# A change to a kernel

A Trainium2 kernel in raw Bass. Each change is traced through the code before it is run; then its result is given, and at the end why.

## The inputs

From the reference program:

~~~python
kernel_name = 'mk_seq_preln_d2_jaxref_r8_1d0784'
~~~

The reference program's inputs, by name, type and shape:

~~~text
L0_attn_x: float32 [2, 1024, 128]
L0_attn_Wq: float32 [128, 128]
L0_attn_Wk: float32 [128, 128]
L0_attn_Wv: float32 [128, 128]
L0_attn_Wo: float32 [128, 128]
L0_attn_W_gamma: float32 [16]
L0_attn_b_gamma: float32 [16]
L0_attn_W_lambda: float32 [16]
L0_attn_b_lambda: float32 [16]
L0_ffn_router_w: float32 [16, 128]
L0_ffn_bias: float32 [16]
L0_ffn_gate_w: float32 [16, 128, 128]
L0_ffn_up_w: float32 [16, 128, 128]
L0_ffn_down_w: float32 [16, 128, 128]
L0_ffn_sh_gate_w: float32 [128, 256]
L0_ffn_sh_up_w: float32 [128, 256]
L0_ffn_sh_down_w: float32 [256, 128]
L1_attn_A: float32 [128, 128]
L1_attn_B: float32 [128, 128]
L1_attn_C: float32 [128, 128]
L1_attn_gamma: float32 [128]
L1_attn_beta: float32 [128]
L1_ffn_q_w: float32 [128, 128]
L1_ffn_q_b: float32 [128]
L1_ffn_k_w: float32 [128, 64]
L1_ffn_k_b: float32 [64]
L1_ffn_v_w: float32 [128, 64]
L1_ffn_v_b: float32 [64]
L1_ffn_o_w: float32 [128, 128]
L1_ffn_o_b: float32 [128]
L1_ffn_router_w: float32 [128, 8]
L1_ffn_router_b: float32 [8]
L1_ffn_w1: float32 [8, 128, 256]
L1_ffn_b1: float32 [8, 256]
L1_ffn_w2: float32 [8, 256, 128]
L1_ffn_b2: float32 [8, 128]
~~~

## The kernel

This version passes the check below. Parts that the changes do not touch are left out, as marked.

~~~python
from contextlib import ExitStack
import concourse.bass as bass
from concourse import mybir
F32 = mybir.dt.float32
I32 = mybir.dt.int32
F16 = mybir.dt.float16
BF16 = mybir.dt.bfloat16
ALU = mybir.AluOpType
ACT = mybir.ActivationFunctionType
AX = mybir.AxisListType.X
B, T, D = 2, 1024, 128
P = 128
NT = B * T // P
TB = T // P
CH = 512
# ... lines 16 to 18 left out
WR = 4
SEG = 256
SEGS = T // SEG
H3, KPH = 16, 4
LAT = H3 * KPH
E1, TOPK = 8, 2
HG = 4
NHG = H3 // HG
# ... lines 27 to 29 left out
FIRST = "first"
class Chain:
    def __init__(self, eng, sem, base=0):
        self.eng, self.sem, self.base, self.n = eng, sem, base, 0
# ... lines 34 to 65 left out
MOMENTS = 3 + RSQRT
# ... lines 67 to 69 left out
def layer_norm(nc, link, dst, src, stats, small, done, n=NT):
    for i in range(n):
        ins = nc.vector.bn_stats(stats[:, i, :], src[:, i, :])
    link(ins)
    ln_moments(nc, link, stats, small)
    for i in range(n):
        nc.vector.tensor_scalar(dst[:, i, :], src[:, i, :], small[:, 0, i:i + 1], small[:, 1, i:i + 1],
                                ALU.subtract, ALU.mult).then_inc(done, 1)
# ... lines 78 to 80 left out
def build(nc, a, out):
    ctx = ExitStack()
    with ctx:
        def sb(name, shape, dt=F32):
            return ctx.enter_context(nc.sbuf_tensor(name, shape, dt))
        def sem(name):
            return ctx.enter_context(nc.semaphore(name))
        banks = ctx.enter_context(nc.psum_tensor("banks", [P, 8, 512], F32))
        ps = [banks[:, i, :] for i in range(8)]
        m = {
# ... lines 91 to 96 stand in the diff
            gated_recurrence(nc, own, a, m, g, ps)
        with ExitStack() as both:
            m["wt"] = both.enter_context(nc.sbuf_tensor("wt", [P, WR, 3, D], F32))
            m["comb"] = both.enter_context(nc.sbuf_tensor("comb", [P, NT, E0], F32))
            with ExitStack() as own:
                grouped_experts(nc, own, a, m, ps)
            with ExitStack() as own:
                gelu_recurrence(nc, own, a, m, ps)
        with ExitStack() as own:
            attention_experts(nc, own, a, m, ps, out)
def scoped(nc, own):
    def sb(name, shape, dt=F32):
        return own.enter_context(nc.sbuf_tensor(name, shape, dt))
    def sem(name):
        return own.enter_context(nc.semaphore(name))
    return sb, sem
def gated_recurrence(nc, own, a, m, g, ps):
    sb, sem = scoped(nc, own)
    x, xn, xT, stats, small, ident = (m[k] for k in ("x", "xn", "xT", "stats", "small", "ident"))
# ... lines 116 to 132 left out
    dve, xn_done, xT_ps, xT_done = sem("a_dve"), sem("a_xn"), sem("a_xT_ps"), sem("a_xT")
# ... lines 134 to 139 left out
    def spread(gate):
        return gate.rearrange("p i (h o) -> p (i h) o", o=1).broadcast_to([P, NT * H1, DK])
    with nc.Block() as block:
        @block.sync
        def _(sp):
# ... lines 145 to 147 left out
            for k, name in enumerate(("W_gamma", "b_gamma", "W_lambda", "b_lambda")):
                src = a[name].rearrange("(o h) -> o h", o=1)
                sp.dma_start(par[:, k, :], src.broadcast_to([P, H1])).then_inc(ld_p, 16)
        @block.scalar
        def _(act):
# ... lines 153 to 155 left out
            wo = a["WoT"].rearrange("(h j) e -> h j e", j=DK)
# ... lines 157 to 313 left out
def turn_tiles(nc, eng, ps, src, ident, ready, turned, first=0):
# ... lines 315 to 318 left out
    sb, sem = scoped(nc, own)
    x, xn, xT, stats, small, ident = (m[k] for k in ("x", "xn", "xT", "stats", "small", "ident"))
# ... lines 321 to 323 left out
    bias = sb("b_bias", [P, E0])
# ... lines 325 to 332 left out
    ld_c, ld_s, ld_w = sem("b_ld_c"), sem("b_ld_s"), [sem(f"b_ld_w{j}") for j in range(WR)]
    dve, xn_done, xT_ps, xT_done = sem("b_dve"), sem("b_xn"), sem("b_xT_ps"), sem("b_xT")
# ... lines 335 to 489 left out
def gelu_recurrence(nc, own, a, m, ps):
    sb, sem = scoped(nc, own)
    x, xn, xT, stats, small, ident = (m[k] for k in ("x", "xn", "xT", "stats", "small", "ident"))
# ... lines 493 to 531 left out
    def chunks(engine, begin, turn, end):
# ... lines 533 to 538 left out
        with engine.Fori(0, ROUNDS - 1) as r:
            turn(SEGS - 1, r, "finished")
        turn(SEGS - 1, ROUNDS - 1, None)
    with nc.Block() as block:
        @block.sync
        def _(sp):
            for k, name in enumerate(("AT", "BT", "CT")):
# ... lines 546 to 551 stand in the diff
                    for j in range(WR):
                        sp.wait_ge(down_ps, c * (4 * E0) + f * (4 * WR) + 4 * (j + 1))
                        sp.dma_start(wt[:, j].rearrange("p m c -> p (m c)"),
                                     w[j, bass.ds(f, 1)].rearrange("o r c -> r (o c)")).then_inc(ld_w[j], 16)
        @block.scalar
        def _(act):
            nc.scalar.preload_act_table(ACT.Gelu)
            def begin(c):
                act.wait_ge(nxT_ps, c + 1)
                nc.scalar.copy(nxT[:, :, 0:SEG], ps[0][:].rearrange("p (b t) -> p b t", b=B)).then_inc(nxT_done, 1)
            def turn(c, r, beside):
                steps = c * SEG + r * RING
                tiles = c * (4 * E0) + r * (4 * WR)
                for s in range(RING):
# ... lines 566 to 569 left out
                    nc.scalar.activation(h1[:, s, :], z, ACT.Gelu, scale=1.0 / ZSCALE).then_inc(h1_done, 1)
                    nc.scalar.activation(hf[:, s, :], z, ACT.Gelu, scale=1.0 / ZSCALE).then_inc(hf_done, 1)
# ... lines 572 to 678 left out
        def _(ve):
# ... lines 680 to 726 left out
            def finished_step(s, r):
                before = r * (2 * (MOMENTS + 1))
                for k, (stats_at, norm_at) in enumerate(((F_STATS, F_NORM), (F_STATS2, F_NORM2))):
# ... lines 730 to 736 left out
                    if stats_at <= s < stats_at + 4:
                        ins = nc.vector.bn_stats(stats4[:, s - stats_at, :], src(s - stats_at))
                        if s == stats_at + 3:
                            ins.then_inc(fm, 1)
                    elif stats_at + 4 <= s < norm_at:
                        step = s - stats_at - 4
# ... lines 743 to 767 left out
            for i in range(4):
                ins = nc.vector.bn_stats(stats4[:, i, :], tiles[i])
# ... lines 770 to 772 left out
            for i in range(4):
                ins = nc.vector.tensor_scalar(yn[:, i, :], tiles[i], small4[:, 0, i:i + 1], small4[:, 1, i:i + 1],
# ... lines 775 to 781 left out
def attention_experts(nc, own, a, m, ps, out):
    sb, sem = scoped(nc, own)
    e = {
# ... lines 785 to 789 left out
        "rb": sb("e_rb", [P, E1]),
        "ld_c": sem("e_ld_c"), "ld_w": [sem("e_ld_w0"), sem("e_ld_w1")],
    }
    with ExitStack() as inner:
        attention(nc, inner, a, m, ps, e)
    gelu_experts(nc, own, a, m, ps, e, out)
PARTS = 3
# ... lines 797 to 810 stand in the diff
    for h in range(H3):
        for t, parts in enumerate(TERMS):
            for side in range(2):
# ... lines 814 to 889 stand in the diff
                c = CHUNKS[q]
                act.wait_ge(xT_ps, 4 * q + 4)
                nc.scalar.copy(xT[:, CH * c:CH * c + CH], ps[c][:]).then_inc(xT_done, 1)
            def q_and_k(q):
# ... lines 894 to 939 stand in the diff
            for c in range(NC):
                act.wait_ge(mla_ps, c + 1)
                nc.scalar.activation(mla[:, CH * c:CH * c + CH], ps[4 + c][:], ACT.Identity, bias=col[:, 1:2]).then_inc(fin, 1)
# ... lines 943 to 959 stand in the diff
                for k in range(PARTS):
                    nc.gpsimd.tensor_copy(part[:, k, at], qk[:, at]).then_inc(split_b, 1)
                    if k < PARTS - 1:
# ... lines 963 to 989 stand in the diff
                c = CHUNKS[q]
                for i in range(4 * c, 4 * c + 4):
                    if i in NORMED:
                        pe.wait_ge(xn_done, NORMED.index(i) + 1)
                    nc.tensor.transpose(ps[c][:, P * (i % 4):P * (i % 4) + P], xn[:, i, :], ident[:]).then_inc(xT_ps, 1)
            def q_and_k(q):
                c = CHUNKS[q]
                pe.wait_ge(xT_done, q + 1)
# ... lines 998 to 1004 stand in the diff
                turn(q)
                q_and_k(q)
            for i in range(NT):
# ... lines 1008 to 1143 stand in the diff
                pe.wait_ge(aoT_done, c + 1)
                nc.tensor.matmul(ps[4 + c][:], wo[:], aoT[:, CH * c:CH * c + CH], start=True, stop=True).then_inc(mla_ps, 1)
# ... lines 1146 to 1152 stand in the diff
            ln_moments(nc, link, stats[:, 0:len(NORMED)], small[:, :, 0:len(NORMED)])
            for q, i in enumerate(NORMED):
                nc.vector.tensor_scalar(xn[:, i, :], x[:, i, :], small[:, 0, q:q + 1], small[:, 1, q:q + 1],
                                        ALU.subtract, ALU.mult).then_inc(xn_done, 1)
            for c in range(NC // B):
                ve.wait_ge(qk_done, CHUNKS.index(c) + 1)
                at = slice(CH * c, CH * c + CH)
                for k in range(PARTS):
                    nc.vector.tensor_copy(part[:, k, at], qk[:, at]).then_inc(split, 1)
# ... lines 1162 to 1235 stand in the diff
    mla, wt, b1, b2, rw, rb = (e[k] for k in ("mla", "wt", "b1", "b2", "rw", "rb"))
    ld_c, ld_w = e["ld_c"], e["ld_w"]
    b1e = sb("e_b1e", [P, 2, 2])
    rank = sb("e_rank", [P, NT, E1 * E1])
    rk = sb("e_rk", [P, NT, E1])
    pr = sb("e_pr", [P, NT, E1])
    tot = sb("e_tot", [P, NT])
# ... lines 1243 to 1245 left out
    dve, logit, arg, ex_done, comb_done = (sem("e_" + n) for n in ("dve", "logit", "arg", "ex", "comb"))
    cT_ps, cT_done, b_ps, b_in, h_ps, act_done, y_ps, acc_done = (
        sem("e_" + n) for n in ("cT_ps", "cT", "b_ps", "b_in", "h", "act", "y", "acc"))
    with nc.Block() as block:
# ... lines 1250 to 1263 left out
        def _(act):
# ... lines 1265 to 1271 left out
            def expert(n, k, turned=None):
                nc.scalar.copy(b1e[:, k], b1[:, bass.ds(n * 2, 2)]).then_inc(b_cur, 1)
                act.wait_ge(b_cur, n + 1)
                for c in range(NC):
                    act.wait_ge(y_ps, n * NC + (c + 1))
                    for h in range(2):
                        act.wait_ge(h_ps, n * (2 * NC) + (2 * c + h + 1))
                        nc.scalar.activation(act_[:, c % 2, h, :], ps[2 * (c % 2) + h][:], ACT.Gelu,
                                             bias=b1e[:, k, h:h + 1]).then_inc(act_done, 1)
# ... lines 1281 to 1288 left out
        def _(pe):
            pe.wait_ge(ld_c, 64)
            for i in range(NT):
                mm = nc.tensor.matmul(ps[6][:, E1 * i:E1 * i + E1], mla[:, P * i:P * i + P], rw[:], start=True, stop=True)
# ... lines 1293 to 1344 left out
        def _(ve):
# ... lines 1346 to 1369 left out
            def expert(n, last=False):
                for c in range(NC):
                    ve.wait_ge(y_ps, n * NC + (c + 3))
                    for i in range(4 * c, 4 * c + 4):
                        ins = nc.vector.scalar_tensor_tensor(out=x[:, i, :], in0=ps[4 + c % 2][:, P * (i % 4):P * (i % 4) + P],
# ... lines 1375 to 1377 left out
                    if last:
# ... lines 1379 to 1381 left out
                        nc.vector.tensor_tensor(xs, xs, ps[6 + c % 2][:], ALU.add).then_inc(b_in, 1)
# ... lines 1383 to 1385 left out
def kernel(**inputs):
# ... lines 1387 to 1391 left out
    arrays = {
        "x": i["L0_attn_x"],
        "WqT": i["L0_attn_Wq"].T, "WkT": i["L0_attn_Wk"].T, "WvT": i["L0_attn_Wv"].T, "WoT": i["L0_attn_Wo"].T,
        "W_gamma": i["L0_attn_W_gamma"], "b_gamma": i["L0_attn_b_gamma"],
        "W_lambda": i["L0_attn_W_lambda"], "b_lambda": i["L0_attn_b_lambda"],
        "ident": np.eye(128, dtype=np.float32),
        "AT": i["L1_attn_A"].T, "BT": i["L1_attn_B"].T, "CT": i["L1_attn_C"].T,
        "gamma": i["L1_attn_gamma"], "beta": i["L1_attn_beta"],
        "wqk": np.concatenate([i["L1_ffn_q_w"].reshape(128, 16, 8)[:, :, :4].reshape(128, 64), i["L1_ffn_k_w"]], axis=1),
# ... lines 1401 to 1408 stand in the diff
        "router0": i["L0_ffn_router_w"].T, "bias0": i["L0_ffn_bias"],
        "moe0": np.concatenate([
            np.concatenate([i["L0_ffn_gate_w"], i["L0_ffn_sh_gate_w"].reshape(128, 2, 128).transpose(1, 0, 2)]),
            np.concatenate([i["L0_ffn_up_w"], i["L0_ffn_sh_up_w"].reshape(128, 2, 128).transpose(1, 0, 2)]),
            np.concatenate([i["L0_ffn_down_w"], i["L0_ffn_sh_down_w"].reshape(2, 128, 128)])], axis=2),
    }
    arrays = {k: np.ascontiguousarray(v) for k, v in arrays.items()}
# ... lines 1416 to 1422 left out
~~~

## The check

Each version is built for the chip and then run in the instruction-level simulator with its race detector on. The run must end, and the outputs must be finite and agree with the reference within bounds. A version can fail by a data race, a semaphore race, a deadlock, NaN or inf, wrong values, a read of memory that it has not written, or a refusal by the build. The simulator fills memory that was never written with NaN and refuses most reads of bytes that still belong to an earlier tile.

## Change 1, to the kernel above

~~~diff
--- before.py
+++ after.py
@@ -91,6 +91,11 @@
             "x": sb("x", [P, NT, D]), "xn": sb("xn", [P, NT, D]), "xT": sb("xT", [P, B * T]),
             "stats": sb("stats", [P, NT, 6]), "small": sb("small", [P, 4, NT]),
             "ident": sb("ident", [P, P]), "banks": banks,
+        }
+        m["att"] = {
+            "wqk": sb("d_wqk", [P, P]), "wv": sb("d_wv", [P, LAT]), "wo": sb("d_wo", [LAT, D]), "col": sb("d_col", [P, 3]),
+            "vb": sb("d_vb", [P, LAT]), "sel": sb("d_sel", [P, NHG, 2, PARTS, P], BF16), "idb": sb("d_idb", [P, P], BF16),
+            "ld_c": sem("d_ldc"),
         }
         g = {"ld_x": [sem(f"ld_x{i}") for i in range(NC)], "ld_id": sem("ld_id")}
         with ExitStack() as own:
@@ -546,6 +551,13 @@
                 sp.dma_start(wABC[:, k, :], a[name]).then_inc(ld_a, 16)
             for k, name in enumerate(("gamma", "beta")):
                 sp.dma_start(gb[:, k, :], a[name].rearrange("(o e) -> o e", o=1).broadcast_to([P, D])).then_inc(ld_a, 16)
+            att = m["att"]
+            for dst, name in (("wqk", "wqk"), ("wv", "wv1"), ("wo", "wo1"), ("idb", "identb")):
+                sp.dma_start(att[dst][:], a[name]).then_inc(att["ld_c"], 16)
+            for k, name in enumerate(("bqk", "ob1", "rows")):
+                sp.dma_start(att["col"][:, k:k + 1], a[name].rearrange("(p o) -> p o", o=1)).then_inc(att["ld_c"], 16)
+            sp.dma_start(att["vb"][:], a["vb1"].rearrange("(o e) -> o e", o=1).broadcast_to([P, LAT])).then_inc(att["ld_c"], 16)
+            sp.dma_start(att["sel"][:].rearrange("p g s k c -> p (g s k c)"), a["sel"]).then_inc(att["ld_c"], 16)
             w = a["moe0"][0:E0].rearrange("(f k) r c -> k f r c", k=WR)
             with nc.sync.Fori(0, SEGS - 1) as c:
                 with nc.sync.Fori(0, E0 // WR) as f:
@@ -797,14 +809,17 @@
 TERMS = ((0, 0), (0, 1), (1, 0), (1, 1), (0, 2), (2, 0))
 MAX_ROW = len(TERMS) * KPH
 GROUPS = B * NHG
-UNITS = HG * TB
-AHEAD = 8
-PIECES = 4
-PIECE = T // PIECES
-NM = 1 + 2 * PARTS
+HALVES = 2 * GROUPS
+UNITS = 16
+ALL_UNITS = HALVES * UNITS
+LAG = 20
+PV_LAG = 3
+NE = 16
+EXP_BANKS = 3
+NM = 2 + 2 * PARTS
+ATT_LOADS = 16 * 9
 TURN_AT = 6
-MAX_AT = UNITS - 2
-READ = 2 * PIECES
+T_END = ALL_UNITS + LAG + TURN_AT
 def selections():
     import numpy as np
     sel = np.zeros((2, H3, KPH, NHG, 2, PARTS, HG, 32), np.float32)
@@ -814,76 +829,88 @@
                 for k in range(KPH):
                     sel[side, h, k, h // HG, side, parts[side], h % HG, t * KPH + k] = 1
     return sel.reshape(P, NHG * 2 * PARTS * P)
+SPREADS = [(n, side, h) for n in range(GROUPS) for side in (1, 0) for h in range(2)]
+def half_of(unit):
+    g, u = unit // UNITS, unit % UNITS
+    return g, g // 2, g % 2, u
+def pair_uses():
+    maxima, turns, n = {}, {}, 0
+    for t in range(T_END):
+        if t < ALL_UNITS:
+            maxima[t] = n
+            n += 1
+        g = (t - LAG - UNITS - TURN_AT) / UNITS
+        if g >= 0 and g == int(g):
+            turns[int(g)] = n
+            n += 1
+    turns[HALVES - 1] = n
+    return maxima, turns
+def slot_uses():
+    spreads, rows, exps, n = {}, {}, {}, 0
+    for i in range(4):
+        spreads[i] = n
+        n += 1
+    for t in range(ALL_UNITS + LAG):
+        i = spread_at(t)
+        if i:
+            spreads[i] = n
+            n += 1
+        unit = t - LAG
+        if unit >= 0:
+            for j in range(2):
+                exps[2 * unit + j] = n
+                n += 1
+        if unit >= -1 and (unit + 1) % UNITS == 0 and unit + 1 < ALL_UNITS:
+            rows[(unit + 1) // UNITS] = n
+            n += 1
+    return spreads, rows, exps
+def spread_at(t):
+    i = 4 + t if t < LAG else 4 + LAG + (t - LAG) // 2 if (t - LAG) % 2 == 0 else 0
+    return i if i < len(SPREADS) else 0
 def attention(nc, own, a, m, ps, e):
     sb, sem = scoped(nc, own)
     x, xn, xT, stats, small, ident = (m[k] for k in ("x", "xn", "xT", "stats", "small", "ident"))
     banks, mla = m["banks"], e["mla"]
+    wqk, wv, wo, col, vb, sel, idb = (m["att"][k] for k in ("wqk", "wv", "wo", "col", "vb", "sel", "idb"))
+    ld_c = m["att"]["ld_c"]
     NORMED = seg_tiles(SEGS - 1)
     CHUNKS = (0, 2, 1, 3)
     assert not [i for i in NORMED if i // 4 in CHUNKS[:2]]
-    wqk = sb("d_wqk", [P, P])
-    wv = sb("d_wv", [P, LAT])
-    wo = sb("d_wo", [LAT, D])
-    col = sb("d_col", [P, 3 + HG])
-    vb = sb("d_vb", [P, LAT])
-    sel = sb("d_sel", [P, NHG, 2, PARTS, P], BF16)
-    idb = sb("d_idb", [P, P], BF16)
     qk = sb("d_qk", [P, B * T])
     part = sb("d_part", [P, PARTS, B * T], BF16)
     vall = sb("d_vall", [P, GROUPS, TB, HG, KPH])
     vs = sb("d_vs", [P, 2, TB, HG, 32])
     rows = sb("d_rows", [P, 2, GROUPS, T], BF16)
-    km = sb("d_km", [P, 2, HG, T], BF16)
-    qh = sb("d_qh", [P, 2, HG, T], BF16)
-    qm = sb("d_qm", [P, 2, T], BF16)
-    mx = sb("d_mx", [P, 2, TB, HG])
-    mtop = sb("d_mtop", [P, TB, HG])
-    mrow = sb("d_mrow", [P, TB, HG, 32], BF16)
-    NE = 2 * HG
-    ex = sb("d_ex", [P, NE, T])
-    ot = sb("d_ot", [P, T])
-    rs = sb("d_rs", [P, TB, HG])
+    qm = sb("d_qm", [P, 2, CH], BF16)
+    mx = sb("d_mx", [P, 2, 2, 4, HG])
+    mtop = sb("d_mtop", [P, 2, 4, HG])
+    mrow = sb("d_mrow", [P, 2, 4, HG, 32], BF16)
+    ex = sb("d_ex", [P, NE, CH])
+    ot = sb("d_ot", [P, 2, CH])
+    rs = sb("d_rs", [P, 4, HG])
     ao = sb("d_ao", [P, NT, LAT])
     aoT = xT[0:LAT]
-    ld_c, dve, xn_done, xT_ps, xT_done = (sem("d_" + n) for n in ("ldc", "dve", "xn", "xT_ps", "xT"))
+    dve, xn_done, xT_ps, xT_done = (sem("d_" + n) for n in ("dve", "xn", "xT_ps", "xT"))
     qk_ps, qk_done, split, v_ps, v_done, hs_in = (sem("d_" + n) for n in ("qk_ps", "qk", "split", "v_ps", "v", "hs"))
     split_b, rest_b = sem("d_split_b"), sem("d_rest_b")
-    r_ps, r_out, km_done, qh_done, vs_done = (sem("d_" + n) for n in ("r_ps", "r_out", "km", "qh", "vs"))
-    s_ps, s_max, qm_ps, qm_out = (sem("d_" + n) for n in ("s_ps", "smax", "qm_ps", "qm_out"))
-    e_ps, e_done, pv, ot_done, ot_ps, ao_done = (sem("d_" + n) for n in ("e_ps", "e", "pv", "ot", "ot_ps", "ao"))
-    aoT_ps, aoT_done, mla_ps, fin = (sem("d_" + n) for n in ("aoT_ps", "aoT", "mla_ps", "fin"))
-    ready, mdve, rs_done = sem("d_ready"), sem("d_mdve"), sem("d_rs")
-    aov = ao[:].rearrange("p (b s) (g c) -> p b g s c", b=B, g=NHG)
-    SPREADS = [(n, side, h) for n in range(GROUPS) for side in (1, 0) for h in range(2)]
-    def bank_of(i):
-        return ps[2 + i % 6]
-    def groups(engine, body):
-        body(0, 0, False, 2)
-        body(1, 1, FIRST, 2)
-        with engine.Fori(1, GROUPS // 2 - 1) as f:
-            for k in range(2):
-                body(f * 2 + k, k, True, 2)
-        body(GROUPS - 2, 0, True, 1)
-        body(GROUPS - 1, 1, True, 0)
+    vs_done, ready, mtop_done, mrow_done, rs_done = (sem("d_" + n) for n in ("vs", "ready", "mtop", "mrow", "rs"))
+    pair_ps, pair_out, slot_ps, slot_out = (sem("d_" + n) for n in ("pair_ps", "pair_out", "slot_ps", "slot_out"))
+    pv, ot_done, aoT_ps, aoT_done, mla_ps, fin = (sem("d_" + n) for n in ("pv", "ot", "aoT_ps", "aoT", "mla_ps", "fin"))
+    MAXIMA, TURNS = pair_uses()
+    SPREAD, QROWS, EXPS = slot_uses()
+    def slot(n):
+        return ps[4 + n % EXP_BANKS]
+    def pair(n):
+        return 2 * (n % 2)
     with nc.Block() as block:
         @block.sync
         def _(sp):
-            sp.dma_start(wqk[:], a["wqk"]).then_inc(ld_c, 16)
-            sp.dma_start(wv[:], a["wv1"]).then_inc(ld_c, 16)
-            sp.dma_start(wo[:], a["wo1"]).then_inc(ld_c, 16)
-            sp.dma_start(col[:, 0:1], a["bqk"].rearrange("(p o) -> p o", o=1)).then_inc(ld_c, 16)
-            sp.dma_start(col[:, 1:2], a["ob1"].rearrange("(p o) -> p o", o=1)).then_inc(ld_c, 16)
-            sp.dma_start(col[:, 2:3 + HG], a["rows"]).then_inc(ld_c, 16)
-            sp.dma_start(vb[:], a["vb1"].rearrange("(o e) -> o e", o=1).broadcast_to([P, LAT])).then_inc(ld_c, 16)
-            sp.dma_start(sel[:].rearrange("p g s k c -> p (g s k c)"), a["sel"]).then_inc(ld_c, 16)
-            sp.dma_start(idb[:], a["identb"]).then_inc(ld_c, 16)
             w = a["moe1"].rearrange("(f k) r c -> k f r c", k=2)
             for k in range(2):
                 sp.dma_start(e["wt"][:, k].rearrange("p m c -> p (m c)"), w[k, 0]).then_inc(e["ld_w"][k], 16)
             for dst, src in ((e["rw"][:], a["router1"]), (e["b1"][:], a["b1T"]), (e["b2"][:], a["b2"]),
                              (e["rb"][:], a["rb1"].rearrange("(o e) -> o e", o=1).broadcast_to([P, E1]))):
                 sp.dma_start(dst, src).then_inc(e["ld_c"], 16)
-        LOADS = 16 * 9
         @block.scalar
         def _(act):
             def turned(q):
@@ -894,46 +921,50 @@
                 c = CHUNKS[q]
                 act.wait_ge(qk_ps, q + 1)
                 nc.scalar.activation(qk[:, CH * c:CH * c + CH], ps[4 + c][:], ACT.Identity, bias=col[:, 0:1]).then_inc(qk_done, 1)
+            act.wait_ge(ld_c, ATT_LOADS)
             turned(0)
             turned(1)
-            act.wait_ge(ld_c, LOADS)
             q_and_k(0)
             q_and_k(1)
             for q in (2, 3):
                 turned(q)
                 q_and_k(q)
             nc.scalar.preload_act_table(ACT.Exp)
-            for i, (n, side, h) in enumerate(SPREADS):
-                act.wait_ge(r_ps, i + 1)
+            def spread(i):
+                n, side, h = SPREADS[i]
+                act.wait_ge(slot_ps, SPREAD[i] + 1)
                 dst = rows[:, side, n, CH * h:CH * h + CH]
                 if side:
-                    nc.scalar.activation(dst, bank_of(i)[:], ACT.Identity, bias=col[:, 2:3]).then_inc(r_out, 1)
+                    nc.scalar.activation(dst, slot(SPREAD[i])[:], ACT.Identity, bias=col[:, 2:3]).then_inc(slot_out, 1)
                 else:
-                    nc.scalar.copy(dst, bank_of(i)[:]).then_inc(r_out, 1)
-            def q_rows(n, k, h):
-                act.wait_ge(qm_ps, n * 2 + (h + 1))
-                nc.scalar.copy(qm[:, k, CH * h:CH * h + CH], ps[h][:]).then_inc(qm_out, 1)
-            def take_outputs(n, h):
-                act.wait_ge(pv, n * (TB * PIECES) + (READ + (TB - 1) * PIECES + 2 * (h + 1)))
-                nc.scalar.copy(ot[:, CH * h:CH * h + CH], ps[6 + h][:]).then_inc(ot_done, 1)
-            def group(n, k, before, after):
-                for u in range(UNITS):
-                    if after and u >= MAX_AT:
-                        q_rows(n + 1, 1 - k, u - MAX_AT)
-                    act.wait_ge(e_ps, n * UNITS + (u + 1))
-                    if u % HG == 0:
-                        act.wait_ge(pv, n * (TB * PIECES) + ((u // HG - 2) * PIECES + PIECES + READ))
-                    nc.scalar.activation(ex[:, u % NE, :], banks[:, 2 + 2 * (u % 2):4 + 2 * (u % 2), :].rearrange("p k c -> p (k c)"),
-                                         ACT.Exp, scale=0.5).then_inc(e_done, 1)
-                    if before and u in (2, 3):
-                        if before is not FIRST:
-                            act.wait_ge(ot_ps, n * 2 + (u - 5))
-                        take_outputs(n - 1, u - 2)
-            for h in range(2):
-                q_rows(0, 0, h)
-            groups(nc.scalar, group)
-            for h in range(2):
-                take_outputs(GROUPS - 1, h)
+                    nc.scalar.copy(dst, slot(SPREAD[i])[:]).then_inc(slot_out, 1)
+            def q_rows(g):
+                act.wait_ge(slot_ps, QROWS[g] + 1)
+                nc.scalar.copy(qm[:, g % 2, :], slot(QROWS[g])[:]).then_inc(slot_out, 1)
+            def exponent(op):
+                act.wait_ge(slot_ps, EXPS[op] + 1)
+                if op % HG == 0 and op >= NE:
+                    act.wait_ge(pv, op // HG - NE // HG + 1)
+                nc.scalar.activation(ex[:, op % NE, :], slot(EXPS[op])[:], ACT.Exp, scale=0.5).then_inc(slot_out, 1)
+            def take_outputs(g):
+                act.wait_ge(pv, TB * g + TB)
+                if g >= 2:
+                    act.wait_ge(pair_ps, TURNS[g - 2] + 1)
+                nc.scalar.copy(ot[:, g % 2, :], ps[7][:]).then_inc(ot_done, 1)
+            for i in range(4):
+                spread(i)
+            for t in range(ALL_UNITS + LAG):
+                if spread_at(t):
+                    spread(spread_at(t))
+                unit = t - LAG
+                if unit >= 0:
+                    exponent(2 * unit)
+                    exponent(2 * unit + 1)
+                    if unit % UNITS == PV_LAG and unit >= UNITS:
+                        take_outputs(unit // UNITS - 1)
+                if unit >= -1 and (unit + 1) % UNITS == 0 and unit + 1 < ALL_UNITS:
+                    q_rows((unit + 1) // UNITS)
+            take_outputs(HALVES - 1)
             for c in range(NC):
                 act.wait_ge(aoT_ps, 4 * c + 4)
                 nc.scalar.copy(aoT[:, CH * c:CH * c + CH], ps[c][0:LAT, :]).then_inc(aoT_done, 1)
@@ -943,17 +974,7 @@
         @block.gpsimd
         def _(pool):
             nc.gpsimd.memset(vs[:], 1.0).then_inc(vs_done, 1)
-            nc.gpsimd.memset(mrow[:].rearrange("p s h c -> p (s h c)"), 0.0).then_inc(ready, 1)
-            pool.wait_ge(xn_done, len(NORMED))
-            lastv = lambda t: t[:].rearrange("p (b c q) d -> p c b q d", b=B, q=SEG // P)[:, SEGS - 1]
-            nc.gpsimd.tensor_tensor(lastv(x), lastv(x), lastv(xn), ALU.add).then_inc(hs_in, 1)
-            def one_head_rows(dst, side, n, done):
-                for hh in range(HG):
-                    src = rows[:, side, bass.ds(n, 1), :].rearrange("p o t -> p (o t)")
-                    nc.gpsimd.tensor_tensor(dst[:, hh, :], src, col[:, 3 + hh:4 + hh].broadcast_to([P, T]), ALU.mult).then_inc(done, 1)
-            def values_of(n, k):
-                src = vall[:, bass.ds(n, 1)].rearrange("p o s h k -> p (o s) h k")
-                nc.gpsimd.tensor_copy(vs[:, k, :, :, 0:KPH], src).then_inc(vs_done, 1)
+            nc.gpsimd.memset(mrow[:].rearrange("p k s h c -> p (k s h c)"), 0.0).then_inc(ready, 1)
             for c in range(NC // B, NC):
                 pool.wait_ge(qk_done, CHUNKS.index(c) + 1)
                 at = slice(CH * c, CH * c + CH)
@@ -963,27 +984,33 @@
                         pool.wait_ge(split_b, PARTS * (c - NC // B) + k + 1)
                         nc.gpsimd.tensor_tensor(qk[:, at], qk[:, at], part[:, k, at], ALU.subtract).then_inc(rest_b, 1)
                         pool.wait_ge(rest_b, (PARTS - 1) * (c - NC // B) + k + 1)
-            pool.wait_ge(ld_c, LOADS)
-            pool.wait_ge(r_out, 4)
-            one_head_rows(km[:, 0], 1, 0, km_done)
-            pool.wait_ge(r_out, 8)
-            one_head_rows(qh[:, 1], 0, 1, qh_done)
+            pool.wait_ge(xn_done, len(NORMED))
+            lastv = lambda t: t[:].rearrange("p (b c q) d -> p c b q d", b=B, q=SEG // P)[:, SEGS - 1]
+            nc.gpsimd.tensor_tensor(lastv(x), lastv(x), lastv(xn), ALU.add).then_inc(hs_in, 1)
+            def values_of(n):
+                if n >= 2:
+                    pool.wait_ge(pv, 2 * TB * (n - 1))
+                nc.gpsimd.tensor_copy(vs[:, n % 2, :, :, 0:KPH], vall[:, n]).then_inc(vs_done, 1)
+            def maxima_to_rows(g):
+                part_of = lambda p: mrow[:, g % 2, :, :, MAX_ROW + p]
+                top = mtop[:, g % 2]
+                pool.wait_ge(mtop_done, g + 1)
+                if g >= 2:
+                    pool.wait_ge(slot_ps, QROWS[g - 2] + 1)
+                nc.gpsimd.tensor_scalar(top, top, -1.0, None, ALU.mult).then_inc(mrow_done, 1)
+                for p in range(PARTS):
+                    pool.wait_ge(mrow_done, NM * g + 2 * p + 1)
+                    nc.gpsimd.tensor_copy(part_of(p), top).then_inc(mrow_done, 1)
+                    if p < PARTS - 1:
+                        pool.wait_ge(mrow_done, NM * g + 2 * p + 2)
+                        nc.gpsimd.tensor_tensor(top, top, part_of(p), ALU.subtract).then_inc(mrow_done, 1)
             pool.wait_ge(v_done, B)
             pool.wait_ge(vs_done, 1)
-            values_of(0, 0)
-            def group(n, k, more):
-                if more:
-                    pool.wait_ge(s_ps, n * (2 * UNITS) + 2 * UNITS)
-                    one_head_rows(qh[:, k], 0, n + 2, qh_done)
-                pool.wait_ge(e_ps, n * UNITS + 1)
-                one_head_rows(km[:, 1 - k], 1, n + 1, km_done)
-                pool.wait_ge(pv, n * (TB * PIECES) + (READ + 1))
-                values_of(n + 1, 1 - k)
-            pool.wait_ge(r_out, len(SPREADS))
-            with nc.gpsimd.Fori(0, GROUPS // 2 - 1) as f:
-                for k in range(2):
-                    group(f * 2 + k, k, True)
-            group(GROUPS - 2, 0, False)
+            pool.wait_ge(ready, 1)
+            for g in range(HALVES):
+                if g % 2 == 0:
+                    values_of(g // 2)
+                maxima_to_rows(g)
         @block.tensor
         def _(pe):
             def turn(q):
@@ -998,7 +1025,7 @@
                 nc.tensor.matmul(ps[4 + c][:], wqk[:], xT[:, CH * c:CH * c + CH], start=True, stop=True).then_inc(qk_ps, 1)
             turn(0)
             turn(1)
-            pe.wait_ge(ld_c, LOADS)
+            pe.wait_ge(ld_c, ATT_LOADS)
             q_and_k(0)
             q_and_k(1)
             for q in (2, 3):
@@ -1008,136 +1035,102 @@
                 nc.tensor.matmul(ps[i // 8][:, LAT * (i % 8):LAT * (i % 8) + LAT], xT[:, P * i:P * i + P], wv[:],
                                  start=True, stop=True).then_inc(v_ps, 1)
             pe.wait_ge(qk_done, NC)
+            def take_slot(n):
+                if n >= EXP_BANKS:
+                    pe.wait_ge(slot_out, n - EXP_BANKS + 1)
+            def take_pair(n):
+                if n >= 2:
+                    pe.wait_ge(pair_out, n - 1)
             def spread(i):
                 n, side, h = SPREADS[i]
                 c = (n // NHG) * T + CH * h
-                if i >= 6:
-                    pe.wait_ge(r_out, i - 5)
+                take_slot(SPREAD[i])
                 if SPREADS[i - 1][0] == NHG - 1 and n == NHG:
                     pe.wait_ge(split_b, PARTS * NC // B)
                 for k in range(PARTS):
                     if i < 4:
                         pe.wait_ge(split, PARTS * (c // CH) + k + 1)
-                    mm = nc.tensor.matmul(bank_of(i)[:], sel[:, n % NHG, side, k, :], part[:, k, c:c + CH],
+                    mm = nc.tensor.matmul(slot(SPREAD[i])[:], sel[:, n % NHG, side, k, :], part[:, k, c:c + CH],
                                           start=(k == 0), stop=(k == PARTS - 1))
-                mm.then_inc(r_ps, 1)
-            def scores(n, k, u, h, seen=None):
-                if seen is None and n is not FIRST:
-                    seen = n * (2 * UNITS) + (2 * u + h - 1)
-                if seen is not None:
-                    pe.wait_ge(s_max, seen)
-                nc.tensor.matmul(ps[h][:], qh[:, k, u % HG, P * (u // HG):P * (u // HG) + P],
-                                 rows[:, 1, bass.ds(0 if n is FIRST else n, 1), CH * h:CH * h + CH].rearrange("p o t -> p (o t)"),
-                                 start=True, stop=True).then_inc(s_ps, 1)
-            def scores_beside(n, k, u, after, h, seen=None):
-                if u + AHEAD < UNITS:
-                    if after >= 1:
-                        scores(n + 1, 1 - k, u + AHEAD, h, seen)
-                elif after >= 2:
-                    if u + AHEAD == UNITS and h == 0:
-                        pe.wait_ge(qh_done, n * HG + 3 * HG)
-                    scores(n + 2, k, u + AHEAD - UNITS, h, seen)
-            def q_and_max(n, h, seen):
-                pe.wait_ge(mdve, n * NM + NM)
-                pe.wait_ge(s_max, seen)
-                nc.tensor.matmul(ps[h][:], idb[:], rows[:, 0, bass.ds(n, 1), CH * h:CH * h + CH].rearrange("p o t -> p (o t)"),
+                mm.then_inc(slot_ps, 1)
+            def scores(unit):
+                g, n, qh, u = half_of(unit)
+                tile, heads, kh = u // 4, u // 2 % 2, u % 2
+                use = MAXIMA[unit]
+                take_pair(use)
+                if u == 0 and qh == 0:
+                    pe.wait_ge(slot_out, SPREAD[4 * n + 3] + 1)
+                at = CH * qh + P * tile
+                for j in range(2):
+                    r = 32 * (2 * heads + j)
+                    mm = nc.tensor.matmul(ps[pair(use) + j][:], rows[r:r + 32, 0, n, at:at + P],
+                                          rows[r:r + 32, 1, n, CH * kh:CH * kh + CH], start=True, stop=True,
+                                          tile_position=(r, 0))
+                mm.then_inc(pair_ps, 1)
+            def q_and_max(g):
+                pe.wait_ge(mrow_done, NM * g + NM)
+                take_slot(QROWS[g])
+                out = slot(QROWS[g])
+                nc.tensor.matmul(out[:], idb[:], rows[:, 0, g // 2, CH * (g % 2):CH * (g % 2) + CH],
                                  start=True, stop=False, skip_group_check=True)
                 for i in range(4):
-                    mm = nc.tensor.matmul(ps[h][:, P * i:P * i + P], mrow[:, 4 * h + i].rearrange("p h c -> p (h c)"), idb[:],
+                    mm = nc.tensor.matmul(out[:, P * i:P * i + P], mrow[:, g % 2, i].rearrange("p h c -> p (h c)"), idb[:],
                                           start=False, stop=True, skip_group_check=True)
-                mm.then_inc(qm_ps, 1)
-            def weights(n, k, u, before):
-                tt, hh = u // HG, u % HG
-                if u >= 2 or before:
-                    pe.wait_ge(e_done, n * UNITS + (u - 1))
-                for h in range(2):
-                    mm = nc.tensor.matmul(ps[2 + 2 * (u % 2) + h][:], km[:, k, hh, P * tt:P * tt + P],
-                                          qm[:, k, CH * h:CH * h + CH], start=True, stop=True)
-                mm.then_inc(e_ps, 1)
-            def values(n, k, v):
-                tt, piece = v // PIECES, v % PIECES
-                if piece == 0:
-                    pe.wait_ge(e_done, n * UNITS + HG * (tt + 1))
-                c = PIECE * piece
-                for hh in range(HG):
-                    mm = nc.tensor.matmul(ps[6 + c // CH][32 * hh:32 * hh + 32, c % CH:c % CH + PIECE], vs[:, k, tt, hh, :],
-                                          ex[:, (HG * tt + hh) % NE, c:c + PIECE],
-                                          start=(tt == 0 and c % CH == 0), stop=(tt == TB - 1),
-                                          tile_position=(0, 32 * hh), skip_group_check=True)
+                mm.then_inc(slot_ps, 1)
+            def weights(unit):
+                g, n, qh, u = half_of(unit)
+                at = P * (u // 2)
+                if u == 0:
+                    pe.wait_ge(slot_out, QROWS[g] + 1)
+                for j in range(2):
+                    r = 32 * (2 * (u % 2) + j)
+                    use = EXPS[2 * unit + j]
+                    take_slot(use)
+                    nc.tensor.matmul(slot(use)[:], rows[r:r + 32, 1, n, at:at + P], qm[r:r + 32, g % 2, :],
+                                     start=True, stop=True, tile_position=(r, 0)).then_inc(slot_ps, 1)
+            def values(k):
+                g, tt = k // TB, k % TB
+                n = g // 2
+                pe.wait_ge(slot_out, EXPS[HG * k + HG - 1] + 1)
+                if tt == 0:
+                    pe.wait_ge(vs_done, n + 2)
+                    if g:
+                        pe.wait_ge(ot_done, g)
+                for piece in range(2):
+                    c = 256 * piece
+                    for hh in range(HG):
+                        mm = nc.tensor.matmul(ps[7][32 * hh:32 * hh + 32, c:c + 256], vs[:, n % 2, tt, hh, :],
+                                              ex[:, (HG * k + hh) % NE, c:c + 256], start=(tt == 0 and piece == 0),
+                                              stop=(tt == TB - 1), tile_position=(0, 32 * hh), skip_group_check=True)
                 mm.then_inc(pv, 1)
-            def values_beside(n, k, u, before):
-                if u < PIECES:
-                    if before:
-                        values(n - 1, 1 - k, UNITS - PIECES + u)
-                    return
-                if u == PIECES:
-                    pe.wait_ge(vs_done, n + 2)
-                if before and u in (PIECES, PIECES + 2):
-                    pe.wait_ge(ot_done, n * 2 - 1 + (u - PIECES) // 2)
-                values(n, k, u - PIECES)
-            def turn_outputs(n, h, seen):
-                pe.wait_ge(ot_done, n * 2 + (h + 1))
-                pe.wait_ge(s_max, seen)
-                for i in range(TB // 2):
-                    mm = nc.tensor.transpose(ps[h][:, P * i:P * i + P], ot[:, CH * h + P * i:CH * h + P * i + P], ident[:])
-                mm.then_inc(ot_ps, 1)
-            def group(n, k, before, after):
-                for u in range(UNITS):
-                    if u == 0:
-                        pe.wait_ge(qm_out, n * 2 + 2)
-                        pe.wait_ge(km_done, n * HG + HG)
-                    turns = before and TURN_AT <= u < TURN_AT + 2
-                    if not turns and not (after and u >= MAX_AT):
-                        scores_beside(n, k, u, after, 0)
-                        weights(n, k, u, before)
-                        scores_beside(n, k, u, after, 1)
-                        values_beside(n, k, u, before)
-                        continue
-                    at = u - (TURN_AT if turns else MAX_AT)
-                    if after == 2 or (after and u + AHEAD < UNITS):
-                        seen = n * (2 * UNITS) + (2 * UNITS + 2 * (u + AHEAD))
-                    else:
-                        seen = GROUPS * 2 * UNITS
-                    if at == 0:
-                        scores_beside(n, k, u, after, 1, seen)
-                    if turns:
-                        turn_outputs(n - 1, at, seen if at == 0 else seen - 1)
-                    else:
-                        q_and_max(n + 1, at, seen if at == 0 else seen - 1)
-                    weights(n, k, u, before)
-                    if at == 1:
-                        scores_beside(n, k, u, after, 0, seen)
-                    values_beside(n, k, u, before)
-                    if turns:
-                        pe.wait_ge(ao_done, n * 2 + (at - 1))
-                    else:
-                        pe.wait_ge(qm_out, n * 2 + (3 + at))
-                    scores_beside(n, k, u, after, at, seen)
+            def turn_outputs(g):
+                use = TURNS[g]
+                pe.wait_ge(ot_done, g + 1)
+                take_pair(use)
+                for i in range(4):
+                    mm = nc.tensor.transpose(ps[pair(use)][:, P * i:P * i + P], ot[:, g % 2, P * i:P * i + P], ident[:])
+                mm.then_inc(pair_ps, 1)
             for i in range(4):
                 spread(i)
-            pe.wait_ge(qh_done, HG)
             pe.wait_ge(v_done, B)
-            done = 4
-            for u in range(UNITS):
-                for h in range(2):
-                    scores(FIRST if u == 0 else 0, 0, u, h)
-                while done < len(SPREADS) and done < 4 + (u + 1):
-                    spread(done)
-                    done += 1
-            pe.wait_ge(qh_done, 2 * HG)
-            pe.wait_ge(ready, 1)
-            for u in range(AHEAD):
-                for h in range(2):
-                    scores(1, 1, u, h)
-            for h in range(2):
-                q_and_max(0, h, 2 * (UNITS + AHEAD))
-            pe.wait_ge(r_out, len(SPREADS))
-            groups(nc.tensor, group)
-            for v in range(UNITS - PIECES, UNITS):
-                values(GROUPS - 1, 1, v)
-            for h in range(2):
-                turn_outputs(GROUPS - 1, h, GROUPS * 2 * UNITS)
-            pe.wait_ge(ao_done, GROUPS * 2)
+            for t in range(T_END):
+                unit = t - LAG
+                if t < ALL_UNITS:
+                    scores(t)
+                if spread_at(t):
+                    spread(spread_at(t))
+                if 0 <= unit < ALL_UNITS:
+                    weights(unit)
+                if unit >= -1 and (unit + 1) % UNITS == 0 and unit + 1 < ALL_UNITS:
+                    q_and_max((unit + 1) // UNITS)
+                done = unit - PV_LAG
+                if done >= 0 and done % 2 == 1 and done < ALL_UNITS:
+                    values(done // 2)
+                g = (unit - UNITS - TURN_AT) / UNITS
+                if g >= 0 and g == int(g):
+                    turn_outputs(int(g))
+            turn_outputs(HALVES - 1)
+            pe.wait_ge(pair_out, TURNS[HALVES - 1] + 1)
             for i in range(NT):
                 nc.tensor.transpose(ps[i // 4][0:LAT, P * (i % 4):P * (i % 4) + P], ao[:, i, :], ident[:]).then_inc(aoT_ps, 1)
             for c in range(NC):
@@ -1146,7 +1139,6 @@
         @block.vector
         def _(ve):
             link = Chain(ve, dve)
-            nc.vector.memset(rs[:], 0.0).then_inc(pv, READ)
             for q, i in enumerate(NORMED):
                 ins = nc.vector.bn_stats(stats[:, q, :], x[:, i, :])
             link(ins)
@@ -1162,74 +1154,47 @@
                     if k < PARTS - 1:
                         ve.wait_ge(split, PARTS * c + k + 1)
                         link(nc.vector.tensor_tensor(qk[:, at], qk[:, at], part[:, k, at], ALU.subtract))
-                if c == 1:
-                    ve.wait_ge(ld_c, LOADS)
-                    for b in range(B):
-                        ve.wait_ge(v_ps, NT)
-                        nc.vector.tensor_tensor(vall[:, NHG * b:NHG * b + NHG].rearrange("p g s h k -> p s g (h k)"),
-                                                ps[b][:].rearrange("p (s g e) -> p s g e", s=TB, g=NHG),
-                                                vb[:].rearrange("p (o g e) -> p o g e", o=1, g=NHG).broadcast_to([P, TB, NHG, HG * KPH]),
-                                                ALU.add).then_inc(v_done, 1)
-                    ve.wait_ge(r_out, 4)
-                    for hh in range(HG):
-                        nc.vector.tensor_scalar(qh[:, 0, hh, :], rows[:, 0, 0, :], col[:, 3 + hh:4 + hh], None,
-                                                ALU.mult).then_inc(qh_done, 1)
-            def maximum(n, u, h, place):
-                ve.wait_ge(s_ps, n * (2 * UNITS) + (2 * u + place + 1))
-                nc.vector.tensor_reduce(mx[:, h, u // HG, u % HG:u % HG + 1], ps[h][:], AX, ALU.max).then_inc(s_max, 1)
-            def maximum_beside(n, u, after, h, place):
-                if u + AHEAD < UNITS:
-                    if after >= 1:
-                        maximum(n + 1, u + AHEAD, h, place)
-                elif after >= 2:
-                    maximum(n + 2, u + AHEAD - UNITS, h, place)
-            def maxima_to_rows(n, step):
-                part_of = lambda p: mrow[:, :, :, MAX_ROW + p]
-                if step == 0:
-                    ve.wait_ge(s_max, n * (2 * UNITS) + 2 * UNITS)
-                    ins = nc.vector.tensor_tensor(mtop[:], mx[:, 0], mx[:, 1], ALU.max)
-                else:
-                    ve.wait_ge(mdve, n * NM + step)
-                    if step == 1:
-                        ins = nc.vector.tensor_scalar(mtop[:], mtop[:], -1.0, None, ALU.mult)
-                    elif step % 2 == 0:
-                        ins = nc.vector.tensor_copy(part_of(step // 2 - 1), mtop[:])
-                    else:
-                        ins = nc.vector.tensor_tensor(mtop[:], mtop[:], part_of(step // 2 - 1), ALU.subtract)
-                ins.then_inc(mdve, 1)
-                if step == 0:
-                    ve.wait_ge(mdve, n * NM + 1)
-            def outputs(n, h):
-                ve.wait_ge(ot_ps, n * 2 + (h + 1))
-                o = ps[h][:].rearrange("p (s q c) -> p s q c", s=4, q=HG)
-                r = rs[:, 4 * h:4 * h + 4, :]
-                nc.vector.reciprocal(r, o[:, :, :, KPH]).then_inc(rs_done, 1)
-                ve.wait_ge(rs_done, n * 2 + (h + 1))
-                dst = aov[:, bass.ds(n // NHG, 1), bass.ds(n % NHG, 1), 4 * h:4 * h + 4, :]
-                nc.vector.tensor_tensor(dst.rearrange("p a c s (q k) -> p (a c s) q k", q=HG), o[:, :, :, 0:KPH],
-                                        r.rearrange("p s (q o) -> p s q o", o=1).broadcast_to([P, 4, HG, KPH]),
-                                        ALU.mult).then_inc(ao_done, 1)
-            def group(n, k, before, after):
-                for u in range(UNITS):
-                    if after and 0 <= u + AHEAD - UNITS < NM:
-                        maxima_to_rows(n + 1, u + AHEAD - UNITS)
-                    swapped = (before and u == TURN_AT) or (after and u == MAX_AT)
-                    for place, h in enumerate((1, 0) if swapped else (0, 1)):
-                        if before and place == 1 and TURN_AT <= u < TURN_AT + 2:
-                            outputs(n - 1, u - TURN_AT)
-                        maximum_beside(n, u, after, h, place)
-            ve.wait_ge(ready, 1)
-            for u in range(UNITS):
-                for h in range(2):
-                    maximum(0, u, h, h)
-            for step in range(NM):
-                maxima_to_rows(0, step)
-            for u in range(AHEAD):
-                for h in range(2):
-                    maximum(1, u, h, h)
-            groups(nc.vector, group)
-            for h in range(2):
-                outputs(GROUPS - 1, h)
+            ve.wait_ge(ld_c, ATT_LOADS)
+            for b in range(B):
+                ve.wait_ge(v_ps, NT)
+                nc.vector.tensor_tensor(vall[:, NHG * b:NHG * b + NHG].rearrange("p g s h k -> p s g (h k)"),
+                                        ps[b][:].rearrange("p (s g e) -> p s g e", s=TB, g=NHG),
+                                        vb[:].rearrange("p (o g e) -> p o g e", o=1, g=NHG).broadcast_to([P, TB, NHG, HG * KPH]),
+                                        ALU.add).then_inc(v_done, 1)
+            def maximum(unit):
+                g, n, qh, u = half_of(unit)
+                tile, heads, kh = u // 4, u // 2 % 2, u % 2
+                use = MAXIMA[unit]
+                ve.wait_ge(pair_ps, use + 1)
+                if u == 0 and g >= 2:
+                    ve.wait_ge(mtop_done, g - 1)
+                nc.vector.tensor_reduce(mx[:, g % 2, kh, tile, 2 * heads:2 * heads + 2], banks[:, pair(use):pair(use) + 2, :],
+                                        AX, ALU.max).then_inc(pair_out, 1)
+            def top_of(g):
+                ve.wait_ge(pair_out, MAXIMA[UNITS * g + UNITS - 1] + 1)
+                if g >= 2:
+                    ve.wait_ge(mrow_done, NM * (g - 1))
+                nc.vector.tensor_tensor(mtop[:, g % 2], mx[:, g % 2, 0], mx[:, g % 2, 1], ALU.max).then_inc(mtop_done, 1)
+            def outputs(g):
+                use = TURNS[g]
+                ve.wait_ge(pair_ps, use + 1)
+                o = ps[pair(use)][:].rearrange("p (s q c) -> p s q c", s=4, q=HG)
+                nc.vector.reciprocal(rs[:], o[:, :, :, KPH]).then_inc(rs_done, 1)
+                ve.wait_ge(rs_done, g + 1)
+                n, i = g // 2, TB * (g // 2 // NHG) + 4 * (g % 2)
+                dst = ao[:, i:i + 4, HG * KPH * (n % NHG):HG * KPH * (n % NHG) + HG * KPH]
+                nc.vector.tensor_tensor(dst.rearrange("p s (q k) -> p s q k", q=HG), o[:, :, :, 0:KPH],
+                                        rs[:].rearrange("p s (q o) -> p s q o", o=1).broadcast_to([P, 4, HG, KPH]),
+                                        ALU.mult).then_inc(pair_out, 1)
+            for t in range(T_END):
+                if t < ALL_UNITS:
+                    maximum(t)
+                if t and t % UNITS == 0 and t <= ALL_UNITS:
+                    top_of(t // UNITS - 1)
+                g = (t - LAG - UNITS - TURN_AT) / UNITS
+                if g >= 0 and g == int(g):
+                    outputs(int(g))
+            outputs(HALVES - 1)
 def gelu_experts(nc, own, a, m, ps, e, out):
     sb, sem = scoped(nc, own)
     x, ident = m["x"], m["ident"]
@@ -1401,8 +1366,7 @@
         "bqk": np.concatenate([i["L1_ffn_q_b"].reshape(16, 8)[:, :4].reshape(64), i["L1_ffn_k_b"]]),
         "wv1": i["L1_ffn_v_w"], "vb1": i["L1_ffn_v_b"], "wo1": i["L1_ffn_o_w"][:LAT], "ob1": i["L1_ffn_o_b"],
         "sel": selections().astype(mb.dt.np(mb.dt.bfloat16)), "identb": np.eye(128).astype(mb.dt.np(mb.dt.bfloat16)),
-        "rows": np.stack([np.tile(np.isin(np.arange(32), MAX_ROW + np.arange(PARTS)), HG)]
-                         + [np.arange(P) // 32 == h for h in range(HG)], axis=1).astype(np.float32),
+        "rows": np.tile(np.isin(np.arange(32), MAX_ROW + np.arange(PARTS)), HG).astype(np.float32),
         "moe1": np.concatenate([i["L1_ffn_w1"], i["L1_ffn_w2"].reshape(8, 2, 128, 128).transpose(0, 2, 1, 3).reshape(8, 128, 256)], axis=2),
         "b1T": i["L1_ffn_b1"].reshape(16, 128).T, "b2": i["L1_ffn_b2"],
         "router1": i["L1_ffn_router_w"], "rb1": i["L1_ffn_router_b"],
~~~

### Trace

1. Hunks in order.
 - `build`: adds `m["att"]` with wqk, wv, wo, col [P, 3], vb, sel, idb and semaphore `d_ldc`.
 - `gelu_recurrence` sync: nine DMAs into those buffers, each adding 16 to `ld_c`.
 - Constants: HALVES, UNITS = 16, LAG = 20, PV_LAG, NE = 16, EXP_BANKS, `NM = 2 + 2 * PARTS`, T_END.
 - New schedule functions: `pair_uses`, `slot_uses`, `spread_at`, `half_of`.
 - `attention` buffers: km and qh removed; qm, mx, mtop, mrow, ot doubled by half; ex is [P, 16, 512]. New semaphores: pair_ps/pair_out, slot_ps/slot_out, mtop_done, mrow_done.
 - Scalar: banks 4..6 drained as slots, bank 7 as outputs.
 - Pool: mrow memset, late residual add, `values_of`, `maxima_to_rows`.
 - PE: row-tiled scores in banks 0..3, weights in 4..6, values in 7, turns in the pairs.
 - DVE: `maximum`, `top_of`, `outputs`.
 - Host: `rows` becomes one vector of 128.

2. Loads. There are four matrices, then bqk, ob1 and rows, then vb and sel: nine. `ATT_LOADS = 16 * 9` is 144, the full sum, so each transfer has landed. `rows` is 1-D with 128 values, and the `"(p o) -> p o"` view with o=1 suits it. ACT, PE and DVE each wait for 144 before first use; col, wqk, vb and sel are covered, the last because PE waits before `q_and_k(0)`.

3. Space. ex was 8·1024·4 = 32768 bytes and is now 16·512·4 = 32768. km and qh (8192·2 bytes each) are gone, so attention shrinks. The roughly 8 KB of persistent buffers now lives through the earlier phases, whose totals are in left-out lines and cannot be formed.

4. Does the slot numbering agree on both engines? `slot_uses` orders a trip as spread, two exps, rows. PE runs `spread`, `weights`, `q_and_max`; ACT runs `spread`, two `exponent`, `q_rows`. The first four spreads are uses 0..3. PE take_slot(3) waits for slot_out 1, so the one reader of bank 4 is done. At t=19 unit is -1 and rows[0] is taken on all sides. `slot_ps` is raised only by PE and `slot_out` only by ACT, in order. The numbering holds.

5. Pair numbering. Turn g falls at t = 42 + 16g; g=14 gives 266 < T_END = 282, and g=15 is the trailing call. `pair_uses` puts the maximum before the turn, as do PE and DVE. Use n waits for pair_out n-1, meaning uses 0..n-2 are drained. Different row tiles could collide in one bank, as the Trainium skill's PSUM page warns, but j=0 and j=1 go to `ps[pair(use) + j]`, separate banks, and the next use of the same pair waits for DVE.

6. Bank 7. values(k) runs at unit 2k+4: values(0) at unit 4, values(7) at unit 18, values(127) at unit 258, t=278, inside 282. It waits for EXPS[4k+3]. ex reuse: op 16 waits for pv ≥ 1, values(0), already issued. `start` is set only for tt=0, piece 0; the zero region is bank × quadrant, so piece 1 finds clear bits and overwrites, each hh in its own quadrant. values(8) waits for ot_done 1, given by ACT at unit 19, before unit 20. This closes.

7. vs. The memset gives vs_done 1 and values_of(0) gives 2; PE waits for n + 2 = 2. values_of(2) waits for pv ≥ 16, all reads of group 0. That closes on `pool.wait_ge(pv, 2 * TB * (n - 1))`.

8. mrow_done: does the number of increments per half equal NM? PARTS = 3, so NM = 2 + 6 = 8. The increments in `maxima_to_rows(g)` are:
 - tensor_scalar by -1: 1.
 - p=0: copy, subtract: 2.
 - p=1: copy, subtract: 2.
 - p=2: copy only, because of `if p < PARTS - 1`: 1.
 The sum is 6. The maximum itself is on DVE and raises `mtop_done`, not `mrow_done`.

9. Run g=0 by hand. DVE top_of(0) at t=16 gives mtop_done 1. Pool: mult → 1; wait 1; copy → 2; wait 2; subtract → 3; wait 3; copy → 4; wait 4; subtract → 5; wait 5; copy → 6. PE at t=19 reaches `pe.wait_ge(mrow_done, NM * g + NM)`, that is ≥ 8, with the count at 6.

10. Can g=1 supply the missing two? It needs mtop_done 2, from top_of(1) at DVE t=32, which needs MAXIMA[31], so PE must issue scores(31). PE is held in trip 19 and has issued scores only through 19. DVE therefore stops at maximum(20), and Pool stops on mtop_done ≥ 2. Even with that value, mult would bring the count to 7 and Pool would then wait for NM·1+1 = 9. Nothing else raises the semaphore: it is a new name, and every added line that names it stands in the diff. ACT is held too, as q_rows(0) needs slot_ps for QROWS[0].

11. Is anything met before this? The first scores wait for slot_out 4 and for v_done 2, after DVE read banks 0 and 1. Slots in banks 4..6 begin after qk_done 4. The rows operands at partitions 32·k start in matching row tiles. The same-engine chain on Pool waits after each step, and the mrow memset is awaited by `ready`. mx is read by top_of after the pair_out wait. The part chunks carry their split waits. No earlier race is seen in the printed lines.

12. Weighing. The one finding is the mismatch of 8 waited against 6 increments of mrow_done. It holds on every schedule: PE stands at q_and_max(0), DVE at maximum(20), Pool at mtop_done 2, and ACT at q_rows(0). An unseen space excess in an earlier phase is only a small rival. The forecast is a deadlock.

Verdict before the run: it deadlocks (chance of passing: 2 in 100).

### Result

The version deadlocked.

~~~text
DeadlockException: Deadlock detected!
simulate(): machine quiescent with 36 timeline(s) still parked — deadlock:
  core 0 I-10442: parked on SemWait { wait: SyncWait { sync_type: semaphore, id: 203, ant_name: Some("d_pair_ps"), wait_mode: sem_ge_imm, wait_value: Some(21), wait_reg: None }, receive_overhead_ns: 7 }
  core 0 I-11047: parked on SemWait { wait: SyncWait { sync_type: semaphore, id: 97, ant_name: Some("barrier_Pool_Activation_PE_DVE_SP_release"), wait_mode: sem_ge_imm, wait_value: Some(1), wait_reg: None }, receive_overhead_ns: 0 }
  core 0 I-5408: parked on SemWait { wait: SyncWait { sync_type: semaphore, id: 205, ant_name: Some("d_slot_ps"), wait_mode: sem_ge_imm, wait_value: Some(25), wait_reg: None }, receive_overhead_ns: 8 }
[cut]
~~~

## Trying a fix

Steps 8 to 10 found it: `NM` is 8, six `mrow_done` increments come. `d_pair_ps` 21 is DVE at `maximum(20)`; `d_slot_ps` 25 is ACT at `q_rows(0)`, QROWS[0] being 24. The rest is cut. `NM` must be 6. Separately, `outputs(15)` lacks order before rewriting `rs`.

~~~diff
--- before.py
+++ after.py
@@ -817,5 +817,5 @@
 NE = 16
 EXP_BANKS = 3
-NM = 2 + 2 * PARTS
+NM = 2 * PARTS
 ATT_LOADS = 16 * 9
 TURN_AT = 6
@@ -1179,4 +1179,5 @@
                 use = TURNS[g]
                 ve.wait_ge(pair_ps, use + 1)
+                ve.wait_ge(pair_out, use)
                 o = ps[pair(use)][:].rearrange("p (s q c) -> p s q c", s=4, q=HG)
                 nc.vector.reciprocal(rs[:], o[:, :, :, KPH]).then_inc(rs_done, 1)
~~~

With NM = 6, each half starts at 6g, waits through 6g + 5 and releases PE at 6g + 6; `top_of` uses the same base. The added wait asks only for DVE's own earlier `pair_out` increments, all issued before it, so it cannot deadlock, and it orders `rs` between the adjacent turns 14 and 15. Everything behind `q_and_max(0)` runs for the first time, so a hidden race or wrong values remain the risk, but the recounted chains close. Chance of passing: 86 in 100.

The patched version passed the check.

The run confirms that the patched version ends without a race report and agrees with the reference; it was not run on a chip. The count is cured and the new schedule kept. The added `ve.wait_ge(pair_out, use)` was not tested alone, so a fault in `rs` is not proven. It applies to all sixteen calls of `outputs`, though only the last pair lacks a maximum between; in the others the reciprocal also waits for the preceding maximum, an order that `rs` does not need.

## Why change 1 failed

The deciding rule comes from the code: a wait can pass only if the increments reach its value. Before the change `NM = 1 + 2 * PARTS` was 7 and matched: the maximum and the six steps after it all raised `mdve` on the Vector engine.

A chip would hang too (not run): the Trainium skill's "Debugging Trainium Hangs" names an unsatisfiable set of semaphore waits as a cause of hangs.

The trace in hindsight. The forecast of the trace was right. Steps 8 to 10 decided it, and they hold. Step 3 left the earlier phases' space open because their lines are left out; the run got as far as the attention block, which settles that. One place went unexamined in the trace: `outputs(14)` and `outputs(15)` have no maximum between them, and `take_pair` for the last turn does not wait for the multiply of `outputs(14)`. So no wait orders that read of the single `rs` before the next `reciprocal`: `ve.wait_ge(pair_ps, use + 1)` stands between them, but it does not count on that multiply. The patched version adds one. Both instructions are on the Vector engine, and whether the check would report the overlap is open.

To carry over. When steps of a counted chain move to another engine with its own semaphore, recount the increments per round, conditional ones included, against the constant that the waits multiply. Check the last rounds separately for single buffers whose ordering came from work between rounds.
